# A change to a kernel

A Trainium2 kernel in Tile for eight cores. Each change is traced through the code before it is run; then its result is given, and at the end why.

## The inputs

From the reference program:

~~~python
kernel_name = 'mk_flamingo_gated_d2_seqx_r4_bf2016'
~~~

The reference program's inputs, by name, type and shape, before any split over the cores:

~~~text
x: bfloat16 [16, 256, 256]
ctx_1024: bfloat16 [16, 77, 256]
mask_BxSxS2_ff0: bfloat16 [16, 256, 77]
g_xattn: bfloat16 [2]
g_ffn: bfloat16 [2]
L0_xattn_w_q: bfloat16 [256, 256]
L0_xattn_b_q: bfloat16 [256]
L0_xattn_w_kv: bfloat16 [256, 512]
L0_xattn_b_kv: bfloat16 [512]
L0_xattn_w_out: bfloat16 [256, 256]
L0_xattn_b_out: bfloat16 [256]
L0_ffn_w1: bfloat16 [8, 256, 1024]
L0_ffn_b1: bfloat16 [8, 1024]
L0_ffn_w2: bfloat16 [8, 1024, 256]
L0_ffn_b2: bfloat16 [8, 256]
L0_ffn_wr: bfloat16 [256, 8]
L0_ffn_br: bfloat16 [8]
L1_xattn_wq_kernel: bfloat16 [256, 256]
L1_xattn_wq_bias: bfloat16 [256]
L1_xattn_wk_kernel: bfloat16 [256, 256]
L1_xattn_wk_bias: bfloat16 [256]
L1_xattn_wv_kernel: bfloat16 [256, 256]
L1_xattn_wv_bias: bfloat16 [256]
L1_ffn_Wg: bfloat16 [256, 8]
L1_ffn_bg: bfloat16 [8]
L1_ffn_W1: bfloat16 [8, 256, 256]
L1_ffn_b1: bfloat16 [8, 256]
L1_ffn_W2: bfloat16 [8, 256, 256]
L1_ffn_b2: bfloat16 [8, 256]
~~~

## The kernel

This version passes the check below.

~~~python
import numpy as np
import concourse.bass as bass
import concourse.tile as tile
from concourse import mybir
from concourse.libnrt import PhysicalAddress, get_dma_mask_from_physical, logical_to_physical_core_id
F32 = mybir.dt.float32
BF = mybir.dt.bfloat16
F16 = mybir.dt.float16
I32 = mybir.dt.int32
U32 = mybir.dt.uint32
AF = mybir.ActivationFunctionType
OP = mybir.AluOpType
AX = mybir.AxisListType
ET = mybir.EngineType
ALL = ("core_a", "core_b", "hbm")
Z = 77
E = 8
def input_shard_spec():
    return {
        "x": (ALL, None, None),
        "ctx_1024": (ALL, None, None),
        "mask_BxSxS2_ff0": (ALL, None, None),
    }
def _bf(a):
    import ml_dtypes
    return np.ascontiguousarray(a).astype(ml_dtypes.bfloat16)
def _consts():
    p = np.arange(128)
    ident = np.eye(128)
    ones = np.ones((128, 128))
    tri = (p[:, None] < p[None, :]).astype(np.float64)
    onerow = np.zeros((128, 128))
    onerow[0] = 1
    hm0 = np.zeros((128, 6))
    hm1 = np.zeros((128, 3))
    for c in range(96):
        hm0[c, c // 16] = 1
        hm1[c, c // 32] = 1
    big = -1e12
    m_sz = np.where(np.arange(Z)[None, :] >= p[:, None], big, 0.0)
    m_zs = np.zeros((128, 128))
    m_zs[:Z] = np.where(np.arange(Z)[:, None] >= p[None, :], big, 0.0)
    parts = (("ident", ident), ("onerow", onerow), ("orow", np.tile(onerow, (1, 2))), ("hm0", hm0), ("hm1", hm1), ("_", np.zeros((128, 1))), ("m_sz", m_sz), ("_2", np.zeros((128, 1))), ("m_zs", m_zs), ("ones", ones), ("tri", tri))
    cb = np.concatenate([v for _, v in parts], axis=1)
    off = {}
    o = 0
    for nme, v in parts:
        off[nme] = (o, v.shape[1])
        o += v.shape[1]
    kr = np.zeros((2, 16, 3, 6, 2, Z))
    for h in range(16):
        kr[0, h, h // 6, h % 6] = 1
    for h in range(8):
        kr[1, h, h // 3, h % 3] = 1
    cf = np.zeros((128, 16), np.float32)
    cf[:, 0:8] = np.arange(8)[None, :]
    for c in range(4):
        cf[:, 8 + c] = p + 128 * c
    hmx = np.repeat(hm0[:96], 2 * Z, axis=1)
    return _bf(cb), off, _bf(kr), cf, np.tile(np.arange(512, dtype=np.float16)[None, :], (128, 1)), _bf(hmx)
def kernel(tc, ins, outs, dbg=None):
    nc = tc.nc
    cb_np, cof, kr_np, cf_np, io_np, hmx_np = _consts()
    d_cb = nc.inline_tensor(cb_np, name="c_cb")
    d_kr = nc.inline_tensor(kr_np, name="c_kr")
    d_cf = nc.inline_tensor(cf_np, name="c_cf")
    d_io = nc.inline_tensor(io_np, name="c_io")
    d_hmx = nc.inline_tensor(hmx_np, name="c_hmx")
    out = outs[0]
    with tc.sbuf_pool(name="cst", bufs=1) as cst, tc.sbuf_pool(name="wk", bufs=1) as wk, tc.psum_pool(name="ps", bufs=1) as ps:
        def big(shape=(128, 1024)):
            return ps.tile(list(shape), F32, name="big", tag="big", bufs=2)
        def sm(shape=(128, 512), dt=F32):
            return ps.tile(list(shape), dt, name="sm", tag="sm", bufs=2)
        def acc(shape=(128, 512), dt=F32):
            return ps.tile(list(shape), dt, name="acc", tag="acc", bufs=2)
        RB1, RB2 = 0, 64
        rr = "(k p) f -> p k f"
        x = cst.tile([128, 4, 256], BF, name="x")
        nhalf = cst.tile([128, 2], F32, name="nhalf")
        rw = cst.tile([128, 4 * 288 + 3 * 256 + 16], BF, name="rw")
        wz = cst.tile([128, 128], BF, name="wz")
        nc.vector.memset(wz[:], 1.0)
        nc.vector.memset(rw[:, 0:576], 0.0)
        nc.vector.memset(nhalf[:], -0.5)
        xv = ins["x"][:, :, :].rearrange("b (t p) f -> p (b t) f", p=128)
        nc.sync.dma_start(out=x[:], in_=xv)
        cb = cst.tile([128, cb_np.shape[1]], BF, name="cb")
        nc.scalar.dma_start(out=cb[:], in_=d_cb[:, :])
        wqp = [cst.tile([128, 2, 288], BF, name=f"wqp{i}") for i in range(2)]
        wkp = [cst.tile([128, 2, 288], BF, name=f"wkp{i}") for i in range(2)]
        wv = [cst.tile([128, 2, 256], BF, name=f"wv{i}") for i in range(2)]
        rows = cst.tile([128, 128], BF, name="rows")
        bqk = [rw[:, j * 288:(j + 1) * 288] for j in range(4)]
        bvb = [rw[:, 1152 + j * 256:1408 + j * 256] for j in range(2)]
        bo = rw[:, 1664:1920]
        brt = [rw[:, 1920 + j * 8:1928 + j * 8] for j in range(2)]
        for i in range(2):
            nc.vector.memset(wqp[i][:, :, 256:288], 0.0)
            nc.vector.memset(wkp[i][:, :, 256:288], 0.0)
        nc.vector.memset(rw[:, 576:1936], 0.0)
        nc.vector.memset(rows[:], 0.0)
        ctx = cst.tile([Z, 2, 256], BF, name="ctx")
        nc.sync.dma_start(out=ctx[:], in_=ins["ctx_1024"][:, :, :].rearrange("b z f -> z b f"))
        nc.gpsimd.dma_start(out=wkp[0][:, :, 0:256], in_=ins["L0_xattn_w_kv"][:, 0:256].rearrange(rr, p=128))
        nc.gpsimd.dma_start(out=wqp[0][:, :, 0:256], in_=ins["L0_xattn_w_q"][:, :].rearrange(rr, p=128))
        def brow(eng, ap, dst):
            eng.dma_start(out=dst[0:1, 0:256], in_=ap.unsqueeze(0))
        brow(nc.sync, ins["L0_xattn_b_kv"][0:256], bqk[1])
        hmx = cst.tile([96, 6, 2 * Z], BF, name="hmx")
        nc.scalar.dma_start(out=hmx[:], in_=d_hmx[:, :].rearrange("p (j z) -> p j z", j=6))
        brow(nc.sync, ins["L0_xattn_b_q"][:], bqk[0])
        nc.scalar.dma_start(out=wv[0][:], in_=ins["L0_xattn_w_kv"][:, 256:512].rearrange(rr, p=128))
        kbd = [cst.tile([112, 3, 6 if i == 0 else 3, 2, Z], BF, name=f"kbd{i}") for i in range(2)]
        nc.sync.dma_start(out=kbd[0][96:112], in_=d_kr[0])
        brow(nc.scalar, ins["L0_xattn_b_kv"][256:512], bvb[0])
        nc.scalar.dma_start(out=wkp[1][:, :, 0:256], in_=ins["L1_xattn_wk_kernel"][:, :].rearrange(rr, p=128))
        nc.scalar.dma_start(out=wv[1][:], in_=ins["L1_xattn_wv_kernel"][:, :].rearrange(rr, p=128))
        brow(nc.sync, ins["L1_xattn_wk_bias"][:], bqk[3])
        brow(nc.sync, ins["L1_xattn_wv_bias"][:], bvb[1])
        msk = cst.tile([128, 4, Z], BF, name="msk")
        nc.sync.dma_start(out=msk[:], in_=ins["mask_BxSxS2_ff0"][:, :, :].rearrange("b (t p) z -> p (b t) z", p=128))
        wout = cst.tile([128, 2, 256], BF, name="wout")
        nc.sync.dma_start(out=wout[:], in_=ins["L0_xattn_w_out"][:, :].rearrange(rr, p=128))
        brow(nc.sync, ins["L0_xattn_b_out"][:], bo)
        gg = cst.tile([128, 4], BF, name="gg")
        nc.sync.dma_start(out=gg[:, 0:2], in_=ins["g_xattn"][:].partition_broadcast(128))
        nc.sync.dma_start(out=gg[:, 2:4], in_=ins["g_ffn"][:].partition_broadcast(128))
        cf = cst.tile([128, 16], F32, name="cf")
        nc.sync.dma_start(out=cf[:], in_=d_cf[:, :])
        def c(name):
            o, w = cof[name]
            return cb[:, o:o + w]
        ident = c("ident")
        w1 = [cst.tile([128, 2, 1024], BF, name=f"w1_{e}", tag=f"wa{e}") for e in range(E)]
        w2 = [cst.tile([128, 8, 256], BF, name=f"w2_{e}") for e in range(E)]
        wrt = [cst.tile([128, 2, 8], BF, name=f"wrt{i}") for i in range(2)]
        io = cst.tile([128, 512], F16, name="io")
        v1 = cst.tile([128, E, 2, 256], BF, name="v1")
        v2 = cst.tile([128, E, 2, 256], BF, name="v2")
        b2w = cst.tile([128, 256], BF, name="b2w")
        selT = cst.tile([128, 4, 128], BF, name="selT")
        yE_all = cst.tile([128, 4, 2, 512], BF, name="yE")
        yE4 = [yE_all[:, e] for e in range(4)]
        yE = yE4 + yE4
        xE4 = [cst.tile([128, 2, 512], BF, name=f"xE{e}") for e in range(4)]
        xE = xE4 + xE4
        xs = cst.tile([128, 2, 1024], BF, name="xs")
        ys = cst.tile([128, 2, 1024], BF, name="ys")
        def late_loads():
            nc.sync.dma_start(out=rows[RB1:RB1 + 64, :], in_=ins["L0_ffn_b1"][:, :].rearrange("e (i c) -> (e i) c", c=128))
            nc.sync.dma_start(out=rows[80:96, :], in_=ins["L1_ffn_b1"][:, :].rearrange("e (i c) -> (e i) c", c=128))
            nc.sync.dma_start(out=rows[RB2:RB2 + 16, :], in_=ins["L0_ffn_b2"][:, :].rearrange("e (i c) -> (e i) c", c=128))
            brow(nc.sync, ins["L1_xattn_wq_bias"][:], bqk[2])
            nc.sync.dma_start(out=wrt[0][:], in_=ins["L0_ffn_wr"][:, :].rearrange(rr, p=128))
            nc.sync.dma_start(out=brt[0][0:1, :], in_=ins["L0_ffn_br"][:].unsqueeze(0))
            nc.sync.dma_start(out=io[:], in_=d_io[:, :])
            nc.sync.dma_start(out=wqp[1][:, :, 0:256], in_=ins["L1_xattn_wq_kernel"][:, :].rearrange(rr, p=128))
            nc.sync.dma_start(out=kbd[1][96:112], in_=d_kr[1, :, :, 0:3])
            for e in range(E):
                nc.sync.dma_start(out=w1[e][:], in_=ins["L0_ffn_w1"][e].rearrange(rr, p=128))
                nc.sync.dma_start(out=w2[e][:], in_=ins["L0_ffn_w2"][e].rearrange(rr, p=128))
            nc.sync.dma_start(out=wrt[1][:], in_=ins["L1_ffn_Wg"][:, :].rearrange(rr, p=128))
            nc.sync.dma_start(out=brt[1][0:1, :], in_=ins["L1_ffn_bg"][:].unsqueeze(0))
            nc.sync.dma_start(out=v1[:], in_=ins["L1_ffn_W1"][:, :, :].rearrange("e (k p) f -> p e k f", p=128))
            nc.sync.dma_start(out=v2[:], in_=ins["L1_ffn_W2"][:, :, :].rearrange("e (k p) f -> p e k f", p=128))
        def late_fills(after):
            for buf, w in ((yE_all[:].rearrange("p e k n -> p (e k n)"), 4096), (xs[:, 0, 512:1024], 512), (xs[:, 1, 512:1024], 512), (selT[:].rearrange("p t s -> p (t s)"), 512), (b2w[:], 256)):
                n = w // 256
                v = buf.rearrange("p (n w) -> p n w", n=n)
                nc.gpsimd.tensor_copy(v[:, :, 0:1], after.unsqueeze(1).broadcast_to([128, n, 1]))
                for j in range(n):
                    nc.gpsimd.memset(v[:, j, :], 0.0)
            nc.sync.dma_start(out=b2w[0:8, :], in_=ins["L1_ffn_b2"][:, :])
        wt = cst.tile([128, 2], F32, name="wt")
        nc.scalar.activation(wt[:, 0:1], nhalf[:, 0:1], AF.Exp)
        tg = cst.tile([128, 4], F32, name="tg")
        nc.gpsimd.memset(kbd[1][0:96].rearrange("p g j b z -> p (g j b z)"), 0.0)
        bTb = cst.tile([128, 64], F32, name="bTb")
        def bias_cols2():
            pT = sm([128, 128])
            nc.tensor.matmul(pT[:, 0:96], lhsT=rows[:], rhs=ident[:, 0:96], start=True, stop=True)
            nc.vector.tensor_copy(bTb[:, 0:16], pT[:, 64:80])
            nc.vector.tensor_copy(bTb[:, 48:64], pT[:, 80:96])
            nc.vector.tensor_copy(bTb[:, 16:48].rearrange("p (a c) -> p a c", c=2), pT[:, 0:64].rearrange("p (a c) -> p a c", c=4)[:, :, 2:4])
        def warm(n, rhs, lhs=None):
            pw = acc()
            for _ in range(n):
                nc.tensor.matmul(pw[:, 0:rhs.shape[1]], lhsT=ident if lhs is None else lhs, rhs=rhs, start=True, stop=True, skip_group_check=True)
        def warm_table(fn, src):
            nc.scalar.activation(wt[0:src.shape[0], 0:1], src, fn)
        inv = float(1.0 / np.sqrt(32.0))
        ctxT = cst.tile([128, 2, 2, Z], BF, name="ctxT")
        warm(36, wz[:], wz[:])
        for b in range(2):
            p = sm([128, 2, 128], BF)
            for k in range(2):
                nc.tensor.transpose(p[:, k, 0:Z], ctx[:, b, k * 128:(k + 1) * 128], ident[0:Z, 0:Z])
            nc.scalar.activation(ctxT[:, :, b, :], p[:, :, 0:Z], AF.Identity)
        va = [cst.tile([Z, 2, 16 if i == 0 else 8, 17 if i == 0 else 33], BF, name=f"va{i}") for i in range(2)]
        def prep_k(i, pool):
            kts = []
            d = 16 if i == 0 else 32
            hg = 96 // d
            for g in range(3):
                p = pool()
                for k in range(2):
                    nc.tensor.matmul(p[0:96, 0:2 * Z], lhsT=wkp[i][:, k, g * 96:(g + 1) * 96], rhs=ctxT[:, k, :, :].rearrange("p b z -> p (b z)"), start=k == 0, stop=False)
                nc.tensor.matmul(p[0:96, 0:2 * Z], lhsT=bqk[2 * i + 1][:, g * 96:(g + 1) * 96], rhs=c("orow")[:, 0:2 * Z], start=False, stop=True)
                nh = min(hg, 256 // d - g * hg)
                if i == 0:
                    kt = wk.tile([96, 2 * Z], BF, name="kt", bufs=3)
                    nc.scalar.activation(kt[:], p[0:96, 0:2 * Z], AF.Identity)
                    kts.append((kt, nh))
                else:
                    for j in range(nh):
                        nc.scalar.activation(kbd[i][32 * j:32 * j + 32, g, j].rearrange("p b z -> p (b z)"), p[32 * j:32 * j + 32, 0:2 * Z], AF.Identity)
            return kts
        def split_k(eng, kts, g):
            kt, nh = kts[g]
            eng.tensor_tensor(
                out=kbd[0][0:96, g, 0:nh].rearrange("p j b z -> p j (b z)"),
                in0=kt[:].unsqueeze(1).broadcast_to([96, nh, 2 * Z]), in1=hmx[:, 0:nh, :], op=OP.mult)
        def prep_v(i, pool):
            d = 16 if i == 0 else 32
            nc.gpsimd.memset(va[i][:, :, :, d:d + 1], 1.0)
            for b in range(2):
                p = pool()
                for k in range(2):
                    nc.tensor.matmul(p[0:Z, 0:256], lhsT=ctxT[:, k, b, :], rhs=wv[i][:, k, :], start=k == 0, stop=False)
                nc.tensor.matmul(p[0:Z, 0:256], lhsT=c("onerow")[:, 0:Z], rhs=bvb[i], start=False, stop=True)
                nc.scalar.activation(va[i][:, b, :, 0:d], p[0:Z, 0:256].rearrange("z (h d) -> z h d", d=d), AF.Identity, scale=1.0 if i == 0 else tg[0:Z, 1:2])
        def ln_stats(xin, b):
            mv = wk.tile([128, 2, 2], F32, name="mv", bufs=3)
            for t in range(2):
                st = wk.tile([128, 6], F32, name="st", bufs=4)
                nc.vector.bn_stats(st[:], xin[:, 2 * b + t, :])
                nc.vector.bn_aggr(mv[:, t, :], st[:])
            rs = wk.tile([128, 2], F32, name="rs", bufs=3)
            ve = wk.tile([128, 2], F32, name="ve", bufs=3)
            nc.vector.tensor_scalar(ve[:].unsqueeze(2), mv[:, :, 1:2], 1e-5, None, OP.add)
            nc.gpsimd.tensor_tensor(rs[:], ve[:], nhalf[:], OP.pow)
            return mv, rs
        def ln_norm(xin, b, xn, o, mv, rs):
            p = sm([128, 2, 256], BF)
            for t in range(2):
                nc.vector.tensor_scalar(xn[:, o + t, :], xin[:, 2 * b + t, :], mv[:, t, 0:1], rs[:, t:t + 1], OP.subtract, OP.mult)
                for k in range(2):
                    nc.tensor.transpose(p[:, k, t * 128:(t + 1) * 128], xn[:, o + t, k * 128:(k + 1) * 128], ident)
            return p
        def ln_out(p, xnT, o, dve):
            if dve:
                nc.vector.tensor_copy(xnT[:, :, o * 128:o * 128 + 256], p[:])
            else:
                nc.scalar.activation(xnT[:, :, o * 128:o * 128 + 256], p[:], AF.Identity)
        def ln_T(xin, b, xn, xnT, o, dve=False):
            mv, rs = ln_stats(xin, b)
            ln_out(ln_norm(xin, b, xn, o, mv, rs), xnT, o, dve)
            return rs
        lastp = {}
        def attention(i, xin, xout, b):
            H = 16 if i == 0 else 8
            d = 256 // H
            hg = 96 // d
            xn = wk.tile([128, 2, 256], BF, name="xa", bufs=2)
            xnT = wk.tile([128, 2, 256], BF, name="xaT", bufs=2)
            mv, rs = ln_stats(xin, b)
            yield "S"
            pT = ln_norm(xin, b, xn, 0, mv, rs)
            yield "N"
            ln_out(pT, xnT, 0, b == 1)
            yield "T"
            qa = wk.tile([112, 3, 256], BF, name="qa", bufs=2)
            for g in range(3):
                p = sm()
                for k in range(2):
                    nc.tensor.matmul(p[0:96, 0:256], lhsT=wqp[i][:, k, g * 96:(g + 1) * 96], rhs=xnT[:, k, :], start=k == 0, stop=False)
                nc.tensor.matmul(p[0:96, 0:256], lhsT=bqk[2 * i][:, g * 96:(g + 1) * 96], rhs=c("orow"), start=False, stop=True)
                nc.scalar.activation(qa[0:96, g, :], p[0:96, 0:256], AF.Identity, scale=1.0 if i == 0 else inv)
            yield "Q"
            nm = wk.tile([128, 2, 112], BF, name="nm", bufs=2)
            nc.gpsimd.memset(nm[:], 0.0)
            def scores(o, g, nh, tt):
                masked = i == 1 or tt == 0
                nc.tensor.matmul(o, lhsT=qa[0:96, g, tt * 128:(tt + 1) * 128], rhs=kbd[i][0:96, g, 0:nh, b, :], start=True, stop=not masked)
                if masked:
                    m = c("m_sz") if i == 0 else msk1[:, 2 * b + tt, :]
                    nc.tensor.matmul(o, lhsT=ident, rhs=m.unsqueeze(1).broadcast_to([128, nh, Z]), start=False, stop=True)
            n2 = H - 2 * hg
            if b == 0:
                for tt in range(2):
                    p = big((128, 2, 512))
                    for g in range(2):
                        scores(p[:, g, 0:hg * Z].rearrange("p (j z) -> p j z", z=Z), g, hg, tt)
                    nc.vector.tensor_reduce(nm[:, tt, 96:96 + 2 * hg].rearrange("p (g j) -> p g j", g=2), p[:, :, 0:hg * Z].rearrange("p g (j z) -> p g j z", z=Z), AX.X, OP.max, negate=True)
                yield "C"
                p = big((128, 2, 512))
                for tt in range(2):
                    scores(p[:, tt, 0:n2 * Z].rearrange("p (j z) -> p j z", z=Z), 2, n2, tt)
                nc.vector.tensor_reduce(nm[:, :, 96 + 2 * hg:96 + H], p[:, :, 0:n2 * Z].rearrange("p t (j z) -> p t j z", z=Z), AX.X, OP.max, negate=True)
            else:
                for tt in range(2):
                    for g in range(3):
                        nh = min(hg, H - g * hg)
                        p = acc()
                        o = p[:, 0:nh * Z].rearrange("p (j z) -> p j z", z=Z)
                        scores(o, g, nh, tt)
                        nc.vector.tensor_reduce(nm[:, tt, 96 + g * hg:96 + g * hg + nh], o, AX.X, OP.max, negate=True)
            yield "D"
            p = sm([128, 256], BF)
            for tt in range(2):
                nc.tensor.transpose(p[0:112, tt * 128:(tt + 1) * 128], nm[:, tt, :], ident)
            nmx = p[96:112, :].unsqueeze(1).broadcast_to([16, 3, 256])
            if b == 0:
                nc.scalar.activation(qa[96:112, :, :], nmx, AF.Identity)
            else:
                nc.vector.tensor_copy(qa[96:112, :, :], nmx)
            yield "M"
            pt = wk.tile([Z, H, 256], BF, name="pt", tag="pt", bufs=2)
            for h0 in range(0, H, 4):
                p = big()
                for j in range(4):
                    g, jj = divmod(h0 + j, hg)
                    o = p[0:Z, j * 256:(j + 1) * 256]
                    nc.tensor.matmul(o, lhsT=kbd[i][0:112, g, jj, b, :], rhs=qa[0:112, g, :], start=True, stop=False, skip_group_check=True)
                    if i == 0:
                        nc.tensor.matmul(o[:, 0:Z], lhsT=ident[0:Z, 0:Z], rhs=c("m_zs")[0:Z, 0:Z], start=False, stop=True, skip_group_check=True)
                    else:
                        nc.tensor.matmul(o, lhsT=ident[0:Z, 0:Z], rhs=mskT[:, b, :], start=False, stop=True, skip_group_check=True)
                nc.scalar.activation(pt[:, h0:h0 + 4, :].rearrange("z h s -> z (h s)"), p[0:Z, :], AF.Exp)
            lastp[i] = pt
            yield "E"
            ao = wk.tile([128, 2, 256], BF, name="ao", bufs=2)
            for tt in range(2):
                t = 2 * b + tt
                p = acc()
                pv = p[:, 0:H * (d + 1)].rearrange("p (h e) -> p h e", e=d + 1)
                for h in range(H):
                    nc.tensor.matmul(pv[:, h, :], lhsT=pt[:, h, tt * 128:(tt + 1) * 128], rhs=va[i][:, b, h, :], start=True, stop=True, skip_group_check=True)
                rc = wk.tile([128, 16], F32, name="rc", bufs=2)
                nc.vector.reciprocal(rc[:, 0:H].unsqueeze(2), pv[:, :, d:d + 1])
                if i == 0:
                    nc.vector.tensor_tensor(ao[:, tt, :].rearrange("p (h d) -> p h d", d=d), pv[:, :, 0:d], rc[:, 0:H].unsqueeze(2).broadcast_to([128, H, d]), OP.mult)
                else:
                    af = wk.tile([128, 256], F32, name="af", bufs=2)
                    nc.vector.tensor_tensor(af[:].rearrange("p (h d) -> p h d", d=d), pv[:, :, 0:d], rc[:, 0:H].unsqueeze(2).broadcast_to([128, H, d]), OP.mult)
                    nc.vector.tensor_tensor(xout[:, t, :], af[:], xin[:, t, :], OP.add)
            if i == 0:
                pp = sm([128, 2, 2, 128], BF)
                for tt in range(2):
                    for k in range(2):
                        nc.tensor.transpose(pp[:, tt, k, :], ao[:, tt, k * 128:(k + 1) * 128], ident)
                aoT = wk.tile([128, 2, 2, 128], BF, name="aoT", bufs=2)
                nc.vector.tensor_copy(aoT[:], pp[:])
                po = sm([128, 2, 256])
                for tt in range(2):
                    nc.tensor.matmul(po[:, tt, :], lhsT=c("onerow"), rhs=bo, start=True, stop=False, skip_group_check=True)
                    for k in range(2):
                        nc.tensor.matmul(po[:, tt, :], lhsT=aoT[:, tt, k, :], rhs=wout[:, k, :], start=False, stop=k == 1, skip_group_check=True)
                sl = slice(2 * b, 2 * b + 2)
                nc.vector.scalar_tensor_tensor(out=xout[:, sl, :], in0=po[:], scalar=tg[:, 0:1], in1=xin[:, sl, :], op0=OP.mult, op1=OP.add)
            yield "F"
        def route(i, b, xnT, m8, ix, o):
            pl = sm([128, 2, 8])
            for t in range(2):
                u = o + t
                for k in range(2):
                    nc.tensor.matmul(pl[:, t, :], lhsT=xnT[:, k, u * 128:(u + 1) * 128], rhs=wrt[i][:, k, :], start=k == 0, stop=False)
                nc.tensor.matmul(pl[:, t, :], lhsT=c("onerow"), rhs=brt[i], start=False, stop=True)
            for t in range(2):
                nc.vector.max(m8[:, 2 * b + t, :], pl[:, t, :])
                nc.vector.max_index(ix[:, 2 * b + t, :], m8[:, 2 * b + t, :], pl[:, t, :])
        def moe1(xin, xout, b):
            xn = wk.tile([128, 2, 256], BF, name="xa", bufs=2)
            xnT = wk.tile([128, 2, 256], BF, name="xaT", bufs=2)
            ln_T(xin, b, xn, xnT, 0)
            m8 = wk.tile([128, 4, 8], F32, name="m8", bufs=2)
            ix = wk.tile([128, 4, 8], U32, name="ix", bufs=2)
            route(1, b, xnT, m8, ix, 0)
            sl = slice(2 * b, 2 * b + 2)
            sel = wk.tile([128, 2, 8], BF, name="sel1", bufs=2)
            nc.vector.tensor_tensor(sel[:], cf[:, 0:8].unsqueeze(1).broadcast_to([128, 2, 8]), ix[:, sl, 0:1].broadcast_to([128, 2, 8]), OP.is_equal)
            yield
            p = sm([128, 2, 128], BF)
            for t in range(2):
                nc.tensor.transpose(p[0:8, t, :], sel[:, t, :], ident)
            nc.vector.tensor_copy(selT[0:8, sl, :], p[0:8, :, :])
            mk = wk.tile([128, E, 256], BF, name="mk", bufs=2)
            for e2 in range(E // 2):
                p = sm([128, 2, 256])
                for j in range(2):
                    for t in range(2):
                        e = 2 * e2 + j
                        nc.tensor.matmul(p[:, j, t * 128:(t + 1) * 128], lhsT=sel[:, t, e:e + 1].broadcast_to([128, 128]), rhs=ident, start=True, stop=True, skip_group_check=True)
                if e2 % 2:
                    nc.scalar.activation(mk[:, 2 * e2:2 * e2 + 2, :], p[:], AF.Identity)
                else:
                    nc.vector.tensor_copy(mk[:, 2 * e2:2 * e2 + 2, :], p[:])
            yield
            hE = wk.tile([128, E, 2, 256], BF, name="hE", tag="pt", bufs=2)
            for e2 in range(E // 2):
                ph = big((128, 2, 2, 256))
                for j in range(2):
                    e = 2 * e2 + j
                    for it in range(2):
                        for k in range(2):
                            nc.tensor.matmul(ph[:, j, it, :], lhsT=v1[:, e, k, it * 128:(it + 1) * 128], rhs=xnT[:, k, :], start=k == 0, stop=k == 1, skip_group_check=True)
                        nc.scalar.activation(hE[:, e, it, :], ph[:, j, it, :], AF.Gelu, bias=bTb[:, 48 + 2 * e + it:49 + 2 * e + it])
            yield
            y = acc([128, 2, 256])
            for t in range(2):
                nc.tensor.matmul(y[:, t, :], lhsT=selT[:, 2 * b + t, :], rhs=b2w[:], start=t == 0, stop=False, skip_group_check=True)
            for e in range(E):
                nc.vector.tensor_tensor(hE[:, e], hE[:, e], mk[:, e, :].unsqueeze(1).broadcast_to([128, 2, 256]), OP.mult)
                for t in range(2):
                    for it in range(2):
                        nc.tensor.matmul(y[:, t, :], lhsT=hE[:, e, it, t * 128:(t + 1) * 128], rhs=v2[:, e, it, :], start=False, stop=e == E - 1 and it == 1, skip_group_check=True)
            for t in range(2):
                nc.vector.scalar_tensor_tensor(out=xout[2 * b + t][:], in0=y[:, t, :], scalar=tg[:, 3:4], in1=xin[:, 2 * b + t, :], op0=OP.mult, op1=OP.add)
        def moe0_in(xin, b, st):
            if b == 0:
                st["xn"] = wk.tile([128, 4, 256], BF, name="xn", bufs=1)
                st["xnT"] = wk.tile([128, 2, 512], BF, name="xnT", bufs=2)
                st["m8"] = wk.tile([128, 4, 8], F32, name="m8", bufs=2)
                st["ix"] = wk.tile([128, 4, 8], U32, name="ix", bufs=2)
            st["rs"] = ln_T(xin, b, st["xn"], st["xnT"], 2 * b)[:, 0:1]
            route(0, b, st["xnT"], st["m8"], st["ix"], 2 * b)
        def moe0(xin, xout, stt):
            nit = 8
            xn, m8, ix = stt["xn"], stt["m8"], stt["ix"]
            sel = wk.tile([128, 4, 16], BF, name="sel", bufs=2)
            iob = cf[:, 0:8].unsqueeze(1).broadcast_to([128, 4, 8])
            ixb = ix[:, :, 0:1].broadcast_to([128, 4, 8])
            nc.vector.tensor_tensor(sel[:, :, 0:8], iob, ixb, OP.is_gt)
            nc.vector.tensor_tensor(sel[:, :, 8:16], iob, ixb, OP.is_equal)
            gs = wk.tile([128, 4], F32, name="gs", bufs=2)
            warm(14, sel[:].rearrange("p t e -> p (t e)"))
            pc = sm([128, 512])
            for t in range(4):
                nc.tensor.matmul(pc[:, 0:16], lhsT=c("ones"), rhs=sel[:, t, :], start=t == 0, stop=t == 3)
            cnt = wk.tile([128, 16], I32, name="cnt", bufs=2)
            nc.vector.tensor_copy(cnt[:, 0:8], pc[:, 0:8])
            nc.vector.tensor_scalar(cnt[:, 8:16], pc[:, 8:16], 1.0, None, OP.max)
            pr = sm([128, 4, 8])
            for t in range(4):
                nc.tensor.matmul(pr[:], lhsT=c("ones"), rhs=sel[:, t, 0:8].unsqueeze(1).broadcast_to([128, 4, 8]), start=t == 0, stop=False, skip_group_check=True)
            for t in range(3):
                nc.tensor.matmul(pr[:, t + 1:4, :], lhsT=c("ones"), rhs=sel[:, t, 8:16].unsqueeze(1).broadcast_to([128, 3 - t, 8]), start=False, stop=False, skip_group_check=True)
            nc.tensor.matmul(pr[:], lhsT=c("tri"), rhs=sel[:, :, 8:16], start=False, stop=True, skip_group_check=True)
            pos = wk.tile([128, 4, 8], F32, name="pos", bufs=2)
            nc.vector.tensor_tensor(pos[:], pr[:], sel[:, :, 8:16], OP.mult)
            slot = wk.tile([128, 4], F32, name="slot", bufs=2)
            nc.vector.tensor_reduce(slot[:], pos[:], AX.X, OP.add)
            sl16 = wk.tile([128, 4], F16, name="sl16", bufs=2)
            nc.vector.tensor_copy(sl16[:], slot[:])
            perm = wk.tile([128, 4, 512], BF, name="perm", tag="perm", bufs=1)
            for t in range(4):
                nc.vector.tensor_scalar(perm[:, t, :], io[:], slot[:, t:t + 1], None, OP.is_equal)
            gd = wk.tile([128, 4], F32, name="gd")
            nc.vector.tensor_tensor(gd[:].unsqueeze(2), m8[:, :, 1:2], m8[:, :, 0:1], OP.subtract)
            nc.scalar.activation(gd[:], gd[:], AF.Exp)
            warm_table(AF.Gelu, gd[:, 0:1])
            gi = wk.tile([128, 4], F32, name="gi")
            nc.vector.tensor_scalar(gi[:], gd[:], 1.0, None, OP.add)
            nc.vector.reciprocal(gi[:], gi[:])
            nc.vector.tensor_scalar(gs[:], gi[:], tg[:, 2:3], None, OP.mult)
            warm(8, perm[:, 0, 0:128])
            px = [sm(), sm()]
            for t in range(4):
                for k in range(2):
                    nc.tensor.matmul(px[k][:], lhsT=xn[:, t, k * 128:(k + 1) * 128], rhs=perm[:, t, :], start=t == 0, stop=t == 3)
            nc.vector.tensor_copy(xs[:, 0, 0:512], px[0][:])
            nc.scalar.activation(xs[:, 1, 0:512], px[1][:], AF.Identity)
            _, ov = nc.values_load_multi_w_load_instructions(cnt[0:1, 0:8], engines=(ET.DVE, ET.Pool), min_val=0, max_val=512, skip_runtime_bounds_check_because="prefix counts over 512 tokens")
            _, cv = nc.values_load_multi_w_load_instructions(cnt[0:1, 8:16], engines=(ET.PE, ET.Activation, ET.DVE), min_val=1, max_val=512, skip_runtime_bounds_check_because="counts over 512 tokens, clamped to 1 or more")
            def window(e):
                eng = nc.vector if e < 4 else nc.gpsimd
                eng.tensor_copy(xE[e][:], xs[:, :, bass.ds(ov[e], 512)])
            for e in range(1, 4):
                window(e)
            one = (1, 1)
            for e in range(0, E, 2):
                nc.tensor.move_shape([nc.tensor.shape_register(2 * e + j) for j in range(4)], [[(1 - j % 2, cv[e + j // 2]), one, one, one] for j in range(4)])
                nc.scalar.move_shape([nc.scalar.shape_register(2 * e + j) for j in range(4)], [[(1, cv[e + j // 2]), (512, 2) if j % 2 else one, one, one] for j in range(4)])
            for e in range(0, E, 4):
                nc.vector.move_shape([nc.vector.shape_register(e + j) for j in range(4)], [[(1, cv[e + j]), one, one, one] for j in range(4)])
            def up(e, hT):
                sp, sz = nc.tensor.shape_register(2 * e), nc.tensor.shape_register(2 * e + 1)
                sa, sa2 = nc.scalar.shape_register(2 * e), nc.scalar.shape_register(2 * e + 1)
                def mm(o, it, start):
                    for k in range(2):
                        nc.tensor.matmul(o.shape_from_register(sp), lhsT=w1[e][:, k, it * 128:(it + 1) * 128], rhs=(xE[e][:, k, :] if e else xs[:, k, 0:512]).shape_from_register(sp), start=start and k == 0, stop=k == 1)
                for i4 in range(0, nit, 4):
                    pb = big((128, 2, 512))
                    for j in range(2):
                        r = RB1 + e * nit + i4 + j
                        nc.tensor.matmul(pb[:, j, :].shape_from_register(sp), lhsT=rows[:], rhs=ident[:, r:r + 1].broadcast_to([128, 512]).shape_from_register(sz), start=True, stop=False)
                        mm(pb[:, j, :], i4 + j, False)
                    nc.scalar.activation(hT[:, i4:i4 + 2, :].shape_from_register(sa2), pb[:].shape_from_register(sa2), AF.Gelu)
                    yield
                    for j in (2, 3):
                        p1 = sm()
                        mm(p1[:], i4 + j, True)
                        nc.scalar.activation(hT[:, i4 + j, :].shape_from_register(sa), p1[:].shape_from_register(sa), AF.Gelu, bias=bTb[:, 14 + e * 4 + i4 // 2 + j:15 + e * 4 + i4 // 2 + j])
                        yield
            def down(e, hT):
                sp, sv = nc.tensor.shape_register(2 * e), nc.vector.shape_register(e)
                for f in range(2):
                    py = acc()
                    for it in range(nit):
                        nc.tensor.matmul(py[:].shape_from_register(sp), lhsT=w2[e][:, it, f * 128:(f + 1) * 128], rhs=hT[:, it, :].shape_from_register(sp), start=it == 0, stop=it == nit - 1)
                        if it == nit // 2 - 1:
                            yield
                    nc.vector.tensor_scalar((yE[e][:, f, :] if e else ys[:, f, 0:512]).shape_from_register(sv), py[:].shape_from_register(sv), bTb[:, e * 2 + f:e * 2 + f + 1], None, OP.add)
                    yield
                if e:
                    nc.vector.tensor_copy(ys[:, :, bass.ds(ov[e], 512)], yE[e])
                yield
            hTs = [wk.tile([128, nit, 512], BF, name="hT", tag="pt", bufs=2)]
            for _ in up(0, hTs[0]):
                pass
            p = acc()
            for t in range(4):
                nc.tensor.matmul(p[:, t * 128:(t + 1) * 128], lhsT=sl16[:, t:t + 1].broadcast_to([128, 128]), rhs=ident, start=True, stop=True, skip_group_check=True)
            slb = wk.tile([128, 512], F16, name="slb", bufs=1)
            nc.vector.tensor_copy(slb[:], p[:])
            permT = wk.tile([128, 4, 512], BF, name="permT", bufs=1)
            for q in range(4):
                nc.vector.tensor_scalar(permT[:, q, :], slb[:], cf[:, 8 + q:9 + q], None, OP.is_equal)
            for e in range(E):
                dn = down(e, hTs[e])
                if e + 1 < E:
                    if e + 4 < E:
                        window(e + 4)
                    hTs.append(wk.tile([128, nit, 512], BF, name="hT", tag="pt", bufs=2))
                    for j, _ in enumerate(up(e + 1, hTs[-1])):
                        if j:
                            next(dn, None)
                for _ in dn:
                    pass
            warm_table(AF.Exp, hTs[-1][:, nit - 1, 0:1])
            ysT = wk.tile([128, 4, 256], BF, name="ysT", tag="perm", bufs=1)
            for q2 in range(2):
                p = sm([128, 2, 2, 128], BF)
                for q in range(2):
                    for f in range(2):
                        cc = (2 * q2 + q) * 128
                        nc.tensor.transpose(p[:, q, f, :], ys[:, f, cc:cc + 128], ident)
                nc.scalar.activation(ysT[:, 2 * q2:2 * q2 + 2, :], p[:].rearrange("p q f c -> p q (f c)"), AF.Identity)
            for t in range(4):
                p = acc([128, 256])
                for q in range(4):
                    nc.tensor.matmul(p[:], lhsT=permT[:, q, t * 128:(t + 1) * 128], rhs=ysT[:, q, :], start=q == 0, stop=q == 3)
                nc.vector.scalar_tensor_tensor(out=xout[:, t, :], in0=p[:], scalar=gs[:, t:t + 1], in1=xin[:, t, :], op0=OP.mult, op1=OP.add)
            warm(50, ysT[:, 0, 0:128])
        def steps(*gens):
            for g in gens:
                next(g, None)
        def run(gens, text):
            for w in text.split():
                got = next(gens[int(w[0])])
                assert got == w[1:], (w, got)
        x1 = cst.tile([128, 4, 256], F32, name="x1", tag="xr", bufs=2)
        msk1 = cst.tile([128, 4, Z], BF, name="msk1")
        mskT = cst.tile([Z, 2, 256], BF, name="mskT")
        def prep_m():
            nc.gpsimd.tensor_scalar(msk1[:], msk[:], -1e9, None, OP.mult)
            for b in range(2):
                p = acc([128, 256], BF)
                for t in range(2):
                    nc.tensor.transpose(p[0:Z, t * 128:(t + 1) * 128], msk1[:, 2 * b + t, :], ident)
                nc.scalar.activation(mskT[:, b, :], p[0:Z, :], AF.Identity)
        ag = (attention(0, x, x1, 0), attention(0, x, x1, 1))
        with tc.manual_schedule(engines={ET.DVE, ET.Activation, ET.PE}):
            run(ag, "0S 1S")
            kts = prep_k(0, acc)
            run(ag, "0N 0T")
            split_k(nc.vector, kts, 0)
            split_k(nc.gpsimd, kts, 2)
            run(ag, "1N")
            split_k(nc.vector, kts, 1)
            run(ag, "1T 0Q 1Q 0C")
            nc.scalar.activation(tg[:], gg[:], AF.Tanh)
            prep_v(0, acc)
            run(ag, "0D")
            prep_k(1, acc)
            run(ag, "1D 0M 0E")
            prep_v(1, acc)
            prep_m()
            run(ag, "1M 1E")
        late_loads()
        run(ag, "0F 1F")
        st0 = {}
        moe0_in(x1, 0, st0)
        warm(14, st0["xnT"][:, 0, 0:128])
        moe0_in(x1, 1, st0)
        warm(8, st0["xn"][:, 2, 0:128])
        warm(10, st0["xnT"][:, 0, 256:384])
        late_fills(st0["rs"])
        if dbg is not None:
            nc.gpsimd.dma_start(out=dbg["x1"][:, :, :].rearrange("t p f -> p t f"), in_=x1[:])
        bias_cols2()
        x2 = cst.tile([128, 4, 256], F32, name="x2", tag="xr", bufs=2)
        moe0(x1, x2, st0)
        if dbg is not None:
            nc.gpsimd.dma_start(out=dbg["x2"][:, :, :].rearrange("t p f -> p t f"), in_=x2[:])
        x3 = cst.tile([128, 4, 256], F32, name="x3", tag="xr", bufs=2)
        mine = [cst.tile([128, 256], BF, name=f"mine{t}") for t in range(4)]
        every = [cst.tile([128, 7, 256], BF, name=f"every{t}", tag=f"wa{t}") for t in range(4)]
        with tc.collective(replica_groups=[list(range(8))], shared_outs=[v[:] for v in every], sems=4) as cc:
            ag = (attention(1, x2, x3, 0), attention(1, x2, x3, 1))
            m0, m1 = moe1(x3, mine, 0), moe1(x3, mine, 1)
            run(ag, "0S 0N 0T 1S 1N 1T 0Q 0C 0D 1Q 0M 0E 1D 1M 0F 1E")
            warm_table(AF.Gelu, lastp[1][0:Z, 7, 255:256])
            steps(m0, m0, m0)
            run(ag, "1F")
            steps(m1, m1, m1, m0, m1)
            if dbg is not None:
                nc.gpsimd.dma_start(out=dbg["x3"][:, :, :].rearrange("t p f -> p t f"), in_=x3[:])
            for arm in tc.SwitchCoreId([ET.Pool, ET.SP]):
                par = arm.node_id_4
                first = arm.logical - arm.logical % 8
                phys = [logical_to_physical_core_id(first % 128 + r, par, trn_type="TRN2") for r in range(8)]
                rank = arm.logical % 8
                if rank:
                    pa = PhysicalAddress.from_phys(phys[0], node_id=par)
                    for t in range(4):
                        cc.remote_dma(every[t][:, rank - 1, :], mine[t][:], remote_sem=cc.sems[t], pid=pa.pnc, routing_id=pa.rid, dma_engine_mask=get_dma_mask_from_physical(phys[rank], phys[0]))
                else:
                    cc.wait_entry_barrier(synchronizes=[v[:] for v in every])
                    inc = sum(bin(get_dma_mask_from_physical(phys[r], phys[0])).count("1") for r in range(1, 8))
                    ov = out[:, :, :].rearrange("(r b) (t p) f -> p r b t f", r=8, p=128)
                    for t in range(4):
                        nc.sync.dma_start(out=ov[:, 0, t // 2, t % 2, :], in_=mine[t][:])
                    for t in range(4):
                        cc.wait_inc(cc.sems[t], inc, acquire=[every[t][:]])
                        nc.sync.dma_start(out=ov[:, 1:8, t // 2, t % 2, :], in_=every[t][:])
~~~

## The check

Each version is built for the chip and then run in the instruction-level simulator with its race detector on. The run must end, and the outputs must be finite and agree with the reference within bounds. A version can fail by a data race, a semaphore race, a deadlock, NaN or inf, wrong values, a read of memory that it has not written, or a refusal by the build. The simulator fills memory that was never written with NaN and refuses most reads of bytes that still belong to an earlier tile. Tile gives a tile its slot at its first write; tiles of one tag take their slots in the order in which the code first writes them, while other ready work may be reordered; a deadlock over slots is found when the kernel is built. The race detector takes semaphore waits and drains, with what follows from them, as order. Queue order serves between TensorE's matmuls and transposes, except in the row-tile case below; on another engine it does not order a compute instruction's write after an earlier compute instruction's read, whatever the distance. It also counts as data races, when nothing orders them, two engines on one PSUM bank and 32-partition quadrant, reads included; two matmuls from different row tiles of one tiling mode into one bank and quadrant; and two Pool instructions in which different Q7 cores both read or both write the same 16 partitions, the cores being counted from each operand's start partition. A wait on an engine's compute instruction covers its earlier compute instructions. Most reads of SBUF or PSUM bytes last written under another tensor's name are refused, padding included.

## Change 1, to the kernel above

~~~diff
--- before.py
+++ after.py
@@ -68,8 +68,8 @@
     d_hmx = nc.inline_tensor(hmx_np, name="c_hmx")
     out = outs[0]
     with tc.sbuf_pool(name="cst", bufs=1) as cst, tc.sbuf_pool(name="wk", bufs=1) as wk, tc.psum_pool(name="ps", bufs=1) as ps:
-        def big(shape=(128, 1024)):
-            return ps.tile(list(shape), F32, name="big", tag="big", bufs=2)
+        def big(shape=(128, 1024), dt=F32):
+            return ps.tile(list(shape), dt, name="big", tag="big", bufs=2)
         def sm(shape=(128, 512), dt=F32):
             return ps.tile(list(shape), dt, name="sm", tag="sm", bufs=2)
         def acc(shape=(128, 512), dt=F32):
@@ -241,8 +241,8 @@
             nc.vector.tensor_scalar(ve[:].unsqueeze(2), mv[:, :, 1:2], 1e-5, None, OP.add)
             nc.gpsimd.tensor_tensor(rs[:], ve[:], nhalf[:], OP.pow)
             return mv, rs
-        def ln_norm(xin, b, xn, o, mv, rs):
-            p = sm([128, 2, 256], BF)
+        def ln_norm(xin, b, xn, o, mv, rs, pool=None):
+            p = (pool or sm)([128, 2, 256], BF)
             for t in range(2):
                 nc.vector.tensor_scalar(xn[:, o + t, :], xin[:, 2 * b + t, :], mv[:, t, 0:1], rs[:, t:t + 1], OP.subtract, OP.mult)
                 for k in range(2):
@@ -266,7 +266,7 @@
             xnT = wk.tile([128, 2, 256], BF, name="xaT", bufs=2)
             mv, rs = ln_stats(xin, b)
             yield "S"
-            pT = ln_norm(xin, b, xn, 0, mv, rs)
+            pT = ln_norm(xin, b, xn, 0, mv, rs, big)
             yield "N"
             ln_out(pT, xnT, 0, b == 1)
             yield "T"
@@ -318,6 +318,8 @@
             yield "M"
             pt = wk.tile([Z, H, 256], BF, name="pt", tag="pt", bufs=2)
             for h0 in range(0, H, 4):
+                if h0 == H // 2:
+                    yield "E1"
                 p = big()
                 for j in range(4):
                     g, jj = divmod(h0 + j, hg)
@@ -329,7 +331,7 @@
                         nc.tensor.matmul(o, lhsT=ident[0:Z, 0:Z], rhs=mskT[:, b, :], start=False, stop=True, skip_group_check=True)
                 nc.scalar.activation(pt[:, h0:h0 + 4, :].rearrange("z h s -> z (h s)"), p[0:Z, :], AF.Exp)
             lastp[i] = pt
-            yield "E"
+            yield "E2"
             ao = wk.tile([128, 2, 256], BF, name="ao", bufs=2)
             for tt in range(2):
                 t = 2 * b + tt
@@ -345,6 +347,7 @@
                     af = wk.tile([128, 256], F32, name="af", bufs=2)
                     nc.vector.tensor_tensor(af[:].rearrange("p (h d) -> p h d", d=d), pv[:, :, 0:d], rc[:, 0:H].unsqueeze(2).broadcast_to([128, H, d]), OP.mult)
                     nc.vector.tensor_tensor(xout[:, t, :], af[:], xin[:, t, :], OP.add)
+            yield "V"
             if i == 0:
                 pp = sm([128, 2, 2, 128], BF)
                 for tt in range(2):
@@ -352,6 +355,7 @@
                         nc.tensor.transpose(pp[:, tt, k, :], ao[:, tt, k * 128:(k + 1) * 128], ident)
                 aoT = wk.tile([128, 2, 2, 128], BF, name="aoT", bufs=2)
                 nc.vector.tensor_copy(aoT[:], pp[:])
+                yield "P"
                 po = sm([128, 2, 256])
                 for tt in range(2):
                     nc.tensor.matmul(po[:, tt, :], lhsT=c("onerow"), rhs=bo, start=True, stop=False, skip_group_check=True)
@@ -423,8 +427,15 @@
                 st["xnT"] = wk.tile([128, 2, 512], BF, name="xnT", bufs=2)
                 st["m8"] = wk.tile([128, 4, 8], F32, name="m8", bufs=2)
                 st["ix"] = wk.tile([128, 4, 8], U32, name="ix", bufs=2)
-            st["rs"] = ln_T(xin, b, st["xn"], st["xnT"], 2 * b)[:, 0:1]
+            mv, rs = ln_stats(xin, b)
+            st["rs"] = rs[:, 0:1]
+            yield "S"
+            p = ln_norm(xin, b, st["xn"], 2 * b, mv, rs)
+            yield "N"
+            ln_out(p, st["xnT"], 2 * b, b == 1)
+            yield "T"
             route(0, b, st["xnT"], st["m8"], st["ix"], 2 * b)
+            yield "R"
         def moe0(xin, xout, stt):
             nit = 8
             xn, m8, ix = stt["xn"], stt["m8"], stt["ix"]
@@ -579,23 +590,17 @@
             split_k(nc.gpsimd, kts, 2)
             run(ag, "1N")
             split_k(nc.vector, kts, 1)
-            run(ag, "1T 0Q 1Q 0C")
+            run(ag, "1T 0Q 0C 1Q 0D")
             nc.scalar.activation(tg[:], gg[:], AF.Tanh)
             prep_v(0, acc)
-            run(ag, "0D")
             prep_k(1, acc)
-            run(ag, "1D 0M 0E")
-            prep_v(1, acc)
-            prep_m()
-            run(ag, "1M 1E")
-        late_loads()
-        run(ag, "0F 1F")
-        st0 = {}
-        moe0_in(x1, 0, st0)
-        warm(14, st0["xnT"][:, 0, 0:128])
-        moe0_in(x1, 1, st0)
-        warm(8, st0["xn"][:, 2, 0:128])
-        warm(10, st0["xnT"][:, 0, 256:384])
+            run(ag, "1D 0M 0E1 0E2 1M 1E1 0V 0P 1E2 0F")
+            late_loads()
+            st0 = {}
+            ag += (moe0_in(x1, 0, st0), moe0_in(x1, 1, st0))
+            run(ag, "2S 1V 2N 1P 2T 1F 3S 2R 3N 3T 3R")
+        prep_v(1, acc)
+        prep_m()
         late_fills(st0["rs"])
         if dbg is not None:
             nc.gpsimd.dma_start(out=dbg["x1"][:, :, :].rearrange("t p f -> p t f"), in_=x1[:])
@@ -610,10 +615,10 @@
         with tc.collective(replica_groups=[list(range(8))], shared_outs=[v[:] for v in every], sems=4) as cc:
             ag = (attention(1, x2, x3, 0), attention(1, x2, x3, 1))
             m0, m1 = moe1(x3, mine, 0), moe1(x3, mine, 1)
-            run(ag, "0S 0N 0T 1S 1N 1T 0Q 0C 0D 1Q 0M 0E 1D 1M 0F 1E")
+            run(ag, "0S 0N 0T 1S 1N 1T 0Q 0C 0D 1Q 0M 0E1 0E2 1D 1M 0V 0F 1E1 1E2")
             warm_table(AF.Gelu, lastp[1][0:Z, 7, 255:256])
             steps(m0, m0, m0)
-            run(ag, "1F")
+            run(ag, "1V 1F")
             steps(m1, m1, m1, m0, m1)
             if dbg is not None:
                 nc.gpsimd.dma_start(out=dbg["x3"][:, :, :].rearrange("t p f -> p t f"), in_=x3[:])
~~~

### Trace

1. The hunks in order.
- `big` gains `dt`: tag "big", two slots of two banks.
- `ln_norm` gains `pool=None`, falling back to `sm`.
- `attention` passes `big` to `ln_norm`, so its bf16 transposes go to tag "big".
- The exp loop yields "E1" at `h0 == H // 2`, and its end becomes "E2".
- New yields: "V" after the value product, and "P" after `aoT` when `i == 0`.
- `moe0_in` becomes a generator S, N, T, R; half 1 evacuates on DVE.
- Layer 0's order string is rewritten. `late_loads` and both `moe0_in` move inside `manual_schedule`, `prep_v(1)` and `prep_m` move after it, and three `warm` calls go.
- Layer 1's order string follows the new labels.

2. Do the labels satisfy `assert got == w[1:]`? For layer 0, `range(0, 16, 4)` gives 0, 4, 8, 12, so E1 falls before the third group. Generator 0 must yield S N T Q C D M E1 E2 V P F. The strings give it S, N, T, Q, C, D, then M E1 E2, V P, F, which matches. Generator 1 has no "C": it is given S, N, T, Q, D, M, E1, E2, then V, P, F. This matches.

`ag += (...)` makes a four-entry tuple, so digits 2 and 3 are valid. Their orders are 2S 2N 2T 2R and 3S 3N 3T 3R. In layer 1, h0 is 0 and 4 and `H // 2` is 4, so E1 occurs; "P" sits under `if i == 0` and is absent. The strings give 0: S N T Q C D M E1 E2 V F, and 1: S N T Q D M E1 E2 V F. No assertion fails.

3. Is the new big tile legal and fully written? The call is `big([128, 2, 256], BF)`, 1024 bytes per partition, inside one bank of a 4096-byte slot. PE transposes bf16 input to a bf16 PSUM tile, and the four transposes cover k in {0,1} and columns 0:128 and 128:256. `ln_out` reads exactly `p[:]`. The Trainium skill's PSUM page says a 2-byte transpose writes slots in pairs in a word and is right where runs are even and aligned; 128-element runs at multiples of 256 bytes satisfy that. Later score matmuls in the slot begin with `start=True`, so leftover bits do not matter.

4. Can tag "big" lock up when PE, ACT and DVE follow program order? First writes are 0N, 1N, two in 0C, one in 0D, two each in 0E1, 0E2, 1E1 and 1E2.
- 0N is freed by the ACT copy in 0T, before 1N is written.
- 1N is freed by the DVE copy in 1T. The first 0C tile reuses 0N's slot and the second reuses 1N's; both evacuations are earlier in the code.
- From 0C onward each tile is reduced or exponentiated in the step that writes it. The last, in 1E2, waits for the exp two tiles before.
No wait points forward.

5. Tag "sm", two slots. The late first writes are 0M, 1M, pp0 (0P), po0 (0F), p2 (2N), pp1 (1P), po1 (1F), pl2 (2R), p3 (3N), pl3 (3R).
- p2 takes pp0's slot, freed by the `aoT` copy in 0P.
- pp1 takes po0's slot, freed by the DVE update in 0F.
- Only p2 spans other work: written in 2N, read in 2T. Between them 1P needs one slot, and p2 holds the other.
- po1 can take p2's slot; 2T precedes 1F in the string, so its ACT copy is already issued.
- pl2 can follow pp1, copied in 1P; p3 can follow po1, read in 1F; pl3 can follow pl2, read by `max` and `max_index` in 2R.
All reads come first in program order.

6. Tag "acc": `prep_v(0)` 2, `prep_k(1)` 3, 1D 6, 0V 2, 1V 2, then `prep_v(1)` 2 and `prep_m` 2. Each tile is drained before the generator or helper moves on. `moe0`'s `warm(14, ...)` comes after. No held tile remains.

7. The `wk` rings.
- `mv`, `rs` and `ve` have three slots: 0S, 1S, 2S, and 3S reuses 0S's. 0N, which reads mv and rs of 0S, lies far earlier.
- `st` has four slots and each is consumed at once.
- `ao` has two, `rc` two; 1V's `rc` waits for 0V's reads.
- `pt` has two: one per half in layer 0. In layer 1, `pt0` is last read in 0V, before `hE` of m0 is written; `pt1` is last read in 1V, before m1's `hE`. `lastp[1]` is set last by 1E2, so `warm_table` reads `pt1` while live.
- The `rs` given to `late_fills` is 3S's; no new `rs` is written before layer 1.

8. Are the inputs of early steps ready? 2S reads `x1[:, 0:2]`, written by 0F, earlier on DVE with a tracked dependency. 3S reads `x1[:, 2:4]`, written by 1F just before it. `st["xn"]` and the others are made at 2S, ahead of 3S. 2R reads columns 0:256 of `xnT`, written in 2T; 3R reads 256:512 from 3T. `wrt[0]` and `brt[0]` come from `late_loads`, which is traced before 2S, so the read does not precede its DMA in the code.

`tg` is written by Tanh before 0F and before `prep_v(1)`. The `prep_k(1)` operands `wkp[1]` and `bqk[3]` are loaded in the early DMAs, and `kbd[1]`'s memset is earlier too.

9. Does delaying `prep_v(1)` and `prep_m` leave a reader ahead? `va[1]`, `msk1` and `mskT` are first read by layer 1's attention, well after them. `ctxT` and `msk` are in single untagged `cst` slots and stay valid.

10. Could Pool cause a cycle? In 2S and 3S `pow` needs DVE's `ve`, issued before, and 2N or 3N on DVE needs its result. Pool is outside the manual set, and its `nm` memsets, `pow` and `split_k` depend only on earlier DVE or ACT work and on the early DMA of `hmx`. Its operands here all start at partition 0, so the core of each partition does not change.

Inside the block, `late_loads` issues from SP only; its targets' memsets were traced earlier, and its DMAs wait for nothing later.

11. Row tiles and banks. The K values 77, 96, 112 and 128 all start at partition 0, so no new row tile appears. The DVE evacuation in 3T has one PSUM input and a bf16 SBUF output, which that page permits. The removed `warm` calls each wrote a scratch acc tile that nothing read. SBUF does not grow.

12. Weighing. Labels match, every slot is freed by an earlier instruction, and each moved reader still follows its writer. The riskiest access is 2N's sm tile held across 1P under fixed engine order; it closes because pp1 takes po0's slot, and `1P` and `2T`, either of which frees a slot for po1, both precede `1F` in the string. Residual doubt lies in how the builder treats the larger manual block. The forecast is a pass.

Verdict before the run: it passes the check (chance of passing: 89 in 100).

### Result

The version passed the check.

## Why change 1 passed

A near version read memory that it had not written, or went out of bounds:

~~~text
concourse.bass_interp.WorkerFailure: Worker process crashed during simulation: 1 (exit code 1), 2 (exit code 1), 3 (exit code 1), 4 (exit code 1), 5 (exit code 1), 6 (exit code 1), 7 (exit code 1), 8 (exit code 1)
Worker 1 raised RuntimeError: Attempt to read data for sbuf tensor wrt0_169 (id: 42) accessed memory that's uninitialized
(The other workers' errors are in this exception's `raised`, and on stderr.)
~~~

From that version to this one:

~~~diff
--- before.py
+++ after.py
@@ -596,8 +596,8 @@
             prep_k(1, acc)
             run(ag, "1D 0M 0E1 0E2 1M 1E1 0V 0P 1E2 0F")
+            late_loads()
             st0 = {}
             ag += (moe0_in(x1, 0, st0), moe0_in(x1, 1, st0))
             run(ag, "2S 1V 2N 1P 2T 1F 3S 2R 3N 3T 3R")
-        late_loads()
         prep_v(1, acc)
         prep_m()
~~~

The place that could most easily have broken is where `moe0_in` moved into the manual block. Its `route(0, b, ...)` reads `wrt[0]` and `brt[0]`, and the DMAs that bring both router weights in stand only inside `late_loads()`. `wrt[0]` has no other writer.

This version calls `late_loads()` before `ag += (moe0_in(x1, 0, st0), moe0_in(x1, 1, st0))` and before `run(ag, "2S 1V 2N 1P 2T 1F 3S 2R 3N 3T 3R")`. The loads are therefore traced before steps `2R` and `3R`, and the router matmuls get a dependency on them.

The near version differs only in that call's position: it stands after the `run`. Its message, an uninitialized read of `wrt0_169`, names the first operand of that kind the router matmul reads. Tile derives order from accesses as traced, so a read traced before the write gets no wait on it.

The new slot holds close too. `p` of `2N` keeps one `sm` slot across `1P`, and `2T` evacuates it before `1F` needs a slot. The `big` tiles of `0N` and `1N` are evacuated in `0T` and `1T`, before `0C`.

On a chip. No chip run of this version is shown, and a pass in the simulator leaves that open.

The trace in hindsight. Step 8 decided it: "`late_loads`, which is traced before 2S, so the read does not precede its DMA in the code". The near run fails on exactly that buffer.

The recounts hold: 1024 bytes per partition for the new `big` tile, E1 before the third of four groups in layer 0, and the `sm` chain pp0, po0, p2, pp1, po1, pl2, p3, pl3, in which `2T` precedes `1F`.

The counts that step 6 gives are right, but its list for `acc` leaves out two earlier users: the one tile of `warm(36, ...)`, which nothing reads, and the three of `prep_k(0, acc)`, which ACT copies out within `prep_k`. Step 9 is false for `msk1`: the transposes in `prep_m` itself read it first, after its write there, so the conclusion stands.

The pass settles the doubt in step 12 about the larger manual block.

To carry over. When a Tile change moves consumers earlier, check for each buffer they read that the call issuing its load is still traced before them, since Tile orders a read only after writes already traced.
